# Re-ordering of the start-up schedule on the four compute engines, with extra warm-up matmuls and some target-row statistics moved into the main loop

A Trainium2 kernel in raw Bass, reviewed for correctness before it was run.

## The reference

~~~python
import numpy as np
import jax
import jax.numpy as jnp
def _softmax(x, axis=-1):
    return jax.nn.softmax(x, axis=axis)
def _gelu(x):
    return jax.nn.gelu(x, approximate=True)
def _silu(x):
    return jax.nn.silu(x)
def _sigmoid(x):
    return jax.nn.sigmoid(x)
def _layernorm(x, axis=-1, eps=1e-05):
    m = jnp.mean(x, axis=axis, keepdims=True)
    v = jnp.var(x, axis=axis, keepdims=True)
    return (x - m) / jnp.sqrt(v + eps)
def _scatter_add(tgt, idx, src, axis=0):
    return tgt.at[idx].add(src)
def _segment_sum(src, seg, n):
    return jax.ops.segment_sum(src, seg, n)
kernel_name = 'mk_adj_preln_d1_adj_r2_5029d9'
def setup_inputs(seed: int=0):
    np.random.seed(seed)
    _w = jnp.asarray
    def _rec_inputs():
        import jax
        import jax.numpy as jnp
        _gk = jax.random.key(seed)
        x = -0.0005207 + 1.001 * jax.random.normal(jax.random.fold_in(_gk, 1), (2048, 256), jnp.float32)
        _w = (1.0 + jnp.arange(2048, dtype=jnp.float32)) ** (-0.5)
        _w = _w / _w.mean()
        _pij = jnp.clip(0.00390625 * _w[:, None] * _w[None, :], 0.0, 1.0)
        _a = jax.random.uniform(jax.random.fold_in(_gk, 2), (2048, 2048)) < _pij
        adj = _a.astype(jnp.int32)
        _nm = jnp.ones((2048,), dtype=bool)
        nodemask = jnp.where(_nm, 1.0, 0.0).astype(jnp.int32)
        return (x, adj, nodemask)
    x, adj, nodemask = _rec_inputs()
    def _L0_gnn_setup():
        import jax, jax.numpy as jnp
        import numpy as np
        D = 256
        H = 8
        HD = D // H
        EPS = 1e-05
        NEG = -1e+30
        def layer_norm(x, scale, bias):
            mu = jnp.mean(x, axis=-1, keepdims=True)
            var = jnp.mean(jnp.square(x - mu), axis=-1, keepdims=True)
            return (x - mu) * jax.lax.rsqrt(var + EPS) * scale + bias
        key = jax.random.key(seed)
        ks = jax.random.split(key, 16)
        S = T = 2048
        inp = {'h_source': jax.random.normal(ks[0], (S, D), jnp.float32), 'h_target': jax.random.normal(ks[1], (T, D), jnp.float32), 'edge_mask': jax.random.randint(ks[2], (T, S), 0, 2, jnp.int32), 'source_mask': jnp.ones((S,), jnp.int32), 'target_mask': jnp.ones((T,), jnp.int32), 'ln1_scale': jnp.ones((D,), jnp.float32), 'ln1_bias': jnp.zeros((D,), jnp.float32), 'Wq': jax.random.normal(ks[3], (D, D), jnp.float32) / np.sqrt(D), 'bq': jnp.zeros((D,), jnp.float32), 'Wk': jax.random.normal(ks[4], (D, D), jnp.float32) / np.sqrt(D), 'bk': jnp.zeros((D,), jnp.float32), 'Wv': jax.random.normal(ks[5], (D, D), jnp.float32) / np.sqrt(D), 'bv': jnp.zeros((D,), jnp.float32), 'Wo': jax.random.normal(ks[6], (D, D), jnp.float32) / np.sqrt(D), 'bo': jnp.zeros((D,), jnp.float32), 'ln2_scale': jnp.ones((D,), jnp.float32), 'ln2_bias': jnp.zeros((D,), jnp.float32), 'W1': jax.random.normal(ks[7], (D, 4 * D), jnp.float32) / np.sqrt(D), 'W2': jax.random.normal(ks[8], (4 * D, D), jnp.float32) / np.sqrt(4 * D)}
        return inp
    _L0_gnn_all = _L0_gnn_setup()
    _L0_gnn_in = {k: v for k, v in _L0_gnn_all.items() if k in ('h_target', 'ln1_scale', 'ln1_bias', 'Wq', 'bq', 'Wk', 'bk', 'Wv', 'bv', 'Wo', 'bo', 'ln2_scale', 'ln2_bias', 'W1', 'W2')}
    del _L0_gnn_all
    return {'x': x, 'adj': adj, 'nodemask': nodemask, 'L0_gnn_h_target': _L0_gnn_in['h_target'], 'L0_gnn_ln1_scale': _L0_gnn_in['ln1_scale'], 'L0_gnn_ln1_bias': _L0_gnn_in['ln1_bias'], 'L0_gnn_Wq': _L0_gnn_in['Wq'], 'L0_gnn_bq': _L0_gnn_in['bq'], 'L0_gnn_Wk': _L0_gnn_in['Wk'], 'L0_gnn_bk': _L0_gnn_in['bk'], 'L0_gnn_Wv': _L0_gnn_in['Wv'], 'L0_gnn_bv': _L0_gnn_in['bv'], 'L0_gnn_Wo': _L0_gnn_in['Wo'], 'L0_gnn_bo': _L0_gnn_in['bo'], 'L0_gnn_ln2_scale': _L0_gnn_in['ln2_scale'], 'L0_gnn_ln2_bias': _L0_gnn_in['ln2_bias'], 'L0_gnn_W1': _L0_gnn_in['W1'], 'L0_gnn_W2': _L0_gnn_in['W2']}
def reference(x, adj, nodemask, L0_gnn_h_target, L0_gnn_ln1_scale, L0_gnn_ln1_bias, L0_gnn_Wq, L0_gnn_bq, L0_gnn_Wk, L0_gnn_bk, L0_gnn_Wv, L0_gnn_bv, L0_gnn_Wo, L0_gnn_bo, L0_gnn_ln2_scale, L0_gnn_ln2_bias, L0_gnn_W1, L0_gnn_W2):
    import jax
    import jax.numpy as jnp
    def _L0_gnn_ref(h_source, h_target, edge_mask, source_mask, target_mask, ln1_scale, ln1_bias, Wq, bq, Wk, bk, Wv, bv, Wo, bo, ln2_scale, ln2_bias, W1, W2):
        import jax, jax.numpy as jnp
        import numpy as np
        D = 256
        H = 8
        HD = D // H
        EPS = 1e-05
        NEG = -1e+30
        def layer_norm(x, scale, bias):
            mu = jnp.mean(x, axis=-1, keepdims=True)
            var = jnp.mean(jnp.square(x - mu), axis=-1, keepdims=True)
            return (x - mu) * jax.lax.rsqrt(var + EPS) * scale + bias
        smask = (source_mask == 1)[:, None]
        tmask = (target_mask == 1)[:, None]
        hs = layer_norm(h_source, ln1_scale, ln1_bias)
        ht = layer_norm(h_target, ln1_scale, ln1_bias)
        hs = jnp.where(smask, hs, 0.0)
        ht = jnp.where(tmask, ht, 0.0)
        T, S = (ht.shape[0], hs.shape[0])
        q = (ht @ Wq + bq).reshape(T, H, HD) / jnp.sqrt(jnp.float32(HD))
        k = (hs @ Wk + bk).reshape(S, H, HD)
        v = (hs @ Wv + bv).reshape(S, H, HD)
        logits = jnp.einsum('thd,shd->hts', q, k)
        logits = jnp.where(edge_mask[None] != 0, logits, NEG)
        probs = jax.nn.softmax(logits, axis=-1)
        ctx = jnp.einsum('hts,shd->thd', probs, v).reshape(T, D)
        attn = ctx @ Wo + bo
        attn = jnp.where(tmask, attn, 0.0)
        ht = ht + attn
        ht = layer_norm(ht, ln2_scale, ln2_bias)
        ht = jnp.where(tmask, ht, 0.0)
        ff = jax.nn.gelu(ht @ W1) @ W2
        return ht + ff
    h = jnp.maximum(_layernorm(x, axis=-1), 0.0)
    x = x + _L0_gnn_ref(h, L0_gnn_h_target, adj, nodemask, nodemask, L0_gnn_ln1_scale, L0_gnn_ln1_bias, L0_gnn_Wq, L0_gnn_bq, L0_gnn_Wk, L0_gnn_bk, L0_gnn_Wv, L0_gnn_bv, L0_gnn_Wo, L0_gnn_bo, L0_gnn_ln2_scale, L0_gnn_ln2_bias, L0_gnn_W1, L0_gnn_W2)
    return x
_drawn_inputs = setup_inputs
def setup_inputs(seed=0):
    import zlib
    import numpy as np
    out = dict(_drawn_inputs(seed))
    spreads = {'L0_gnn_ln1_scale': (1.0, 0.2),
     'L0_gnn_ln1_bias': (0.0, 0.1),
     'L0_gnn_bq': (0.0, 0.415),
     'L0_gnn_bk': (0.0, 0.8),
     'L0_gnn_bv': (0.0, 0.1),
     'L0_gnn_bo': (0.0, 0.1),
     'L0_gnn_ln2_scale': (1.0, 0.2),
     'L0_gnn_ln2_bias': (0.0, 0.1)}
    factors = {}
    for name, (base, spread) in spreads.items():
        noise = np.random.default_rng([zlib.crc32(name.encode()), seed]).standard_normal(out[name].shape)
        drawn = base * np.exp(spread * noise) if base else spread * noise
        out[name] = jnp.asarray(drawn.astype(out[name].dtype))
    for name, factor in factors.items():
        out[name] = (out[name] * factor).astype(out[name].dtype)
    return out
~~~

## The kernel before

This version passed the check below.

Parts that the change does not touch are left out, as marked.

~~~python
from contextlib import ExitStack
import concourse.bass as bass
from concourse import mybir
F32 = mybir.dt.float32
F16 = mybir.dt.float16
BF16 = mybir.dt.bfloat16
I32 = mybir.dt.int32
ALU = mybir.AluOpType
ACT = mybir.ActivationFunctionType
AX = mybir.AxisListType.X
P = 128
N = 2048
D = 256
H = 8
HD = D // H
F = 4 * D
NT = N // P
DC = D // P
FC = F // P
TB = 512
TT = TB // P
NTB = N // TB
HALF = N // 2
UNITS = NTB * H
STEPS = NT
PAIRS = 2 * TT
TILES = UNITS * STEPS
AHEAD = 5
SLOTS = 8
LEAD = 14
RAMP = PAIRS
FILL = 4
V_DVE = 3
ROWS = 3 * HD
SHIFT_ROW = ROWS
VW = 2 * HD + 1
VS = VW + 1
BIG = 1e30
EPS = 1e-5
INV_SQRT_HD = float(HD) ** -0.5
SHIFT_MAX = 65504.0
MEAN_W = 2.0 ** -11
DEAD_W = 2.0 ** -67
PLACE = 3 * 16
WIDE, UNREAD = 64, 20
GROUPS = ("t0", 0, 1, 2, 3)
SHIFT_STEP = 8
CT_AT = {(2, 2): 0, (2, 5): 1}
WO_AT = {(2, 11): 0, (3, 1): 1}
QT_AT = {(3, 5): 0, (3, 11): 1}
TARGET_STEPS = (8, 10, 13, 15)
QP_AT = {(4, 1): 0, (4, 11): 1}
HT_AT = {(5, 1): 0, (5, 4): 1}
MASK_DVE = [(1, 0), (2, 3), (2, 6), (3, 2), (3, 7), (4, 3), (4, 7), (5, 3)]
LOAD_AT = [0, 0, 1, 2, 2, 3, 4, 4]
FIRST_DVE = 6
SUM_AT = [(0, 3), (0, 11), (1, 5), (1, 11)]
NORM_AT = [(0, 7), (1, 1), (1, 7), (1, 12)]
NORM_STEPS = H // 2
HIGH_AT = [3, 4, 5, 6, 7, 12, 13, 14]
LOW_AT = [4, 5, 6, 7, 13, 14, 15, 21]
DVE_LO = [(10, 14)] + [(4, 9, 14) if u % H == 5 else (2, 6, 10, 14) for u in range(1, UNITS - 2)] + [tuple(range(1, STEPS, 2))] * 2
def head_of(r):
    return r % 2 * TT + r // 2
def aux_job(u, s):
    k, r = divmod(u, H)
    if s == SHIFT_STEP + (u == 0):
        return ("shift", u + 1) if u + 1 < UNITS else None
    if k + 1 < NTB and (r, s) in QT_AT:
# ... lines 70 to 85 left out
AUX = aux_numbers()
def early_pair(e):
    return e // PAIRS, e % TT, e % PAIRS // TT
def pairs_at(u, j):
    if u == 0:
        first = RAMP + FILL + (2 * j if j < 2 else j + 2)
        return range(first, first + (2 if j < 2 else 1))
    first = u * PAIRS + LEAD + j
# ... lines 94 to 101 left out
LO_DONE = lo_counts()
# ... lines 103 to 110 left out
def masks_dve(k, i):
    return min(i + 1, FIRST_DVE) if k == 0 else PAIRS * (k - 1) + FIRST_DVE + i + 1
def gnn_kernel(nc, x, adj, nodemask, h_target, ln1_scale, ln1_bias, Wq, bq, Wk, bk, Wv, bv, Wo, bo,
               ln2_scale, ln2_bias, W1, W2, out):
    with ExitStack() as top:
        def sb(name, shape, dt):
            return top.enter_context(nc.sbuf_tensor(name, shape, dt))
        def psum(name, shape, dt=F32):
            return top.enter_context(nc.psum_tensor(name, shape, dt))
        def sem(name):
            return top.enter_context(nc.semaphore(name))
        kT = sb("kT", [P, NTB, H, TB], F16)
        qT = sb("qT", [P, 2, H, TB], F16)
        v_sb = sb("v_sb", [P, NT, H, VS], F16)
        tgt = sb("tgt", [P, NT, D], F32)
        mask_nat = sb("mask_nat", [P, 2, TT, N], BF16)
        nT = sb("nT", [P, NTB, DC, TB], F32)
        w_f16 = sb("w_f16", [P, 4 * DC * F], F16)
        prob = sb("prob", [P, SLOTS, TB], F32)
        prob_lo = sb("prob_lo", [P, SLOTS, TB], F16)
        raw = sb("raw", [P, 2, TT * H * VW], F32)
        adj_in = sb("adj_in", [P, 2, HALF], I32)
        cT = sb("cT", [P, DC, TB], F32)
        nTq = sb("nTq", [P, 2, DC, TB], F32)
        q_stage = sb("q_stage", [P, 2, DC, TB], F16)
        wq = sb("wq", [P, DC, D], F32)
        wo = sb("wo", [P, DC, D], F32)
        ident32 = sb("ident32", [P, P], F32)
        identb = sb("identb", [P, P], BF16)
        nidentb = sb("nidentb", [P, P], BF16)
        ident16 = sb("ident16", [P, P], F16)
# ... lines 142 to 147 left out
        rden = sb("rden", [P, TT * H], F32)
        node_f = sb("node_f", [P, NT], F32)
        node_b = sb("node_b", [P, NT], BF16)
        node_i = sb("node_i", [NT, P], I32)
        node_r = sb("node_r", [NT, P], F32)
        vec_r = sb("vec_r", [NT, P], F32)
        cols = sb("cols", [P, 10, DC], F32)
        big = sb("big", [P, 3], F32)
        st_x = sb("st_x", [P, NT, 6], F32)
        mv_x = sb("mv_x", [P, NT, 2], F32)
        mv_z = sb("mv_z", [P, NT, 2], F32)
# ... lines 159 to 262 left out
        def mask_ready(eng, k, h):
            eng.wait_ge(mask_dve, masks_dve(k, h * TT + TT - 1))
            if k == 0 and h == 1:
                eng.wait_ge(mask_pool, PAIRS - FIRST_DVE)
        def masks_free(eng, k):
            if k == 1:
# ... lines 269 to 273 left out
        with nc.Block() as block:
            @block.sync
            def _(sp):
                def rows(dram, c):
                    return dram[c * TB:(c + 1) * TB, :].rearrange("(t p) d -> p t d", p=P)
                def load_adj(k, i):
                    h, t = half_of(i)
                    slot, use = adj_use(k, i)
                    if k > 0:
                        kk, ii = (k, i - 2) if i >= 2 else (k - 1, i + PAIRS - 2)
                        sp.wait_ge(mask_dve, masks_dve(kk, ii if kk > 0 else i))
                    sp.dma_start(adj_home(k, i), adj[k * TB + t * P:k * TB + (t + 1) * P, h * HALF:(h + 1) * HALF]).then_inc(
                        adj_here[slot], 16)
                def place(dst, stage, g, part, r, done):
# ... lines 288 to 339 left out
                for g in range(2, TT):
                    place_q(0, range(g, g + 1))
                    for c in range(NTB):
                        place_k(c, range(g, g + 1))
                sp.wait_ge(v_ready, NT // 2)
                sp.wait_ge(feat_done, DC)
                for i, (dst, w) in enumerate(((w1, W1), (w2, W2))):
# ... lines 347 to 365 left out
                for i in range(4):
                    sp.wait_ge(stored[i], NT // 4 * 16)
            @block.tensor
            def _(pe):
                def mm(dst, w, m, start, stop, **more):
                    return nc.tensor.matmul(dst, w, m, start=start, stop=stop, **more)
                def turn_rows(g):
# ... lines 373 to 377 left out
                    for c in range(DC):
# ... lines 379 to 383 left out
                        last.then_inc(tp_ready, 1)
                def project(g):
                    what = GROUPS[g]
                    if what == "t0":
# ... lines 388 to 394 left out
                    for m in range(DC):
# ... lines 396 to 403 left out
                        last.then_inc(kq_ready, 1)
                def values(i):
                    bank = value_bank(i)
                    if i == 0:
# ... lines 408 to 420 left out
                    last.then_inc(v_ready, 1)
                def early_scores(e, i):
                    u, t, half = early_pair(e)
                    k, h = divmod(u, H)
# ... lines 425 to 441 left out
                def scores(n):
# ... lines 443 to 454 left out
                    for t in range(TT):
                        mm(score[n % 2][:, t * P:(t + 1) * P], mask_nat[:, k % 2, t, m * P:(m + 1) * P], nidentb[:, :],
                           t == 0, False, skip_group_check=True)
                    last = mm(score[n % 2][:, :], kT[0:ROWS + 1, m // TT, h, m % TT * P:(m % TT + 1) * P],
                              q_block(k)[0:ROWS + 1, h, :], False, True, skip_group_check=True)
                    last.then_inc(score_ready, 1)
                def context(n):
                    u, m = divmod(n, STEPS)
                    if m == 0:
                        if u == 0:
                            pe.wait_ge(mean_done, 2)
                            value_read(pe, V_DVE - 1)
                            pe.wait_ge(v_lo_pool, NT // 2 - V_DVE)
                            pe.wait_ge(zeroed, 2)
                        else:
# ... lines 470 to 472 left out
                    if m == STEPS - 1:
                        mm(ctx_v, dead_w[:, :], mean_v[:, head_of(u % H), 0:VW].unsqueeze(1).to_broadcast([P, TT, VW]), False, False,
                           skip_group_check=True)
                    v_h = v_sb[:, m, head_of(u % H), 0:VW]
                    for t in range(TT):
                        part = slice(t * P, (t + 1) * P)
                        mm(ctx_v[:, t, :], prob_hi(n % SLOTS)[:, part], v_h, m == 0 and t == 0, False, skip_group_check=True)
                        last = mm(ctx_v[:, t, :], prob_lo[:, n % SLOTS, part], v_h, False, m == STEPS - 1, skip_group_check=True)
                    last.then_inc(ctx_done, 1)
                def aux_free(job):
                    if AUX[job] > 0:
                        pe.wait_ge(aux_done, AUX[job])
                def shift_row(u):
                    pe.wait_ge(shift_ready, u + 1)
                    if u == 0:
                        value_read(pe, 5)
                    aux_free(("shift", u))
                    for t in range(TT):
                        last = mm(aux[0:SHIFT_ROW + 1, t * P:(t + 1) * P], shift[:, t, :], ident16[:, :], True, True)
                    last.then_inc(aux_ready, 1)
                def mean_values():
                    pe.wait_ge(feat_done, DC)
                    value_read(pe, 4)
                    for c in range(DC):
                        last = mm(ctx[:, 0:D], feat_all[:, c:c + 1].to_broadcast([P, P]), wkv[:, 1, c, :], c == 0, c == DC - 1)
                    last.then_inc(mean_ready, 1)
                def turn_context(k, c):
# ... lines 500 to 504 left out
                def out_row(k, t):
# ... lines 506 to 508 left out
                    for c in range(DC):
                        mm(dst, cT[:, c, t * P:(t + 1) * P], wo[:, c, :], c == 0, False, skip_group_check=True)
                    for c in range(DC):
                        last = mm(dst[:, c * P:(c + 1) * P], nTq[:, k % 2, c, t * P:(t + 1) * P], ident32[:, :], False,
                                  c == DC - 1, skip_group_check=True)
                    if t % 2 == 1:
                        last.then_inc(aux_ready, 1)
# ... lines 516 to 521 left out
                def queries(k, m, c):
                    if c == 0:
                        aux_free(("qp", k, m))
                    last = mm(aux[:, :], wq[:, c, m * P:(m + 1) * P], nTq[:, k % 2, c, :], c == 0, c == DC - 1)
                    if c == DC - 1:
                        last.then_inc(aux_ready, 1)
# ... lines 528 to 533 left out
                pe.wait_ge(vec_in, PAIRS * 16)
                nc.tensor.transpose(ctx[:, 0:NT], vec_r[:, :], ident32[0:NT, 0:NT]).then_inc(turned, 1)
                pe.wait_ge(node_01, 1)
                nc.tensor.transpose(aux[:, 0:NT], node_r[:, :], ident32[0:NT, 0:NT]).then_inc(turned, 1)
                pe.wait_ge(node_ready, 1)
                for n in range(NT):
                    bank = early[n // PAIRS]
                    last = mm(bank[:, n % PAIRS * P:(n % PAIRS + 1) * P], node_b[:, n:n + 1].to_broadcast([P, P]), identb[:, :],
                              True, True)
                    if n % PAIRS == PAIRS - 1:
                        last.then_inc(bc_ready, 1)
                pe.wait_ge(wo_in, 16)
                for m in range(DC):
                    for c in range(DC):
                        last = mm(ctx[:, m * WIDE:(m + 1) * WIDE], wo[:, c, m * P:(m + 1) * P], BV[:, c:c + 1].to_broadcast([P, WIDE]), c == 0, c == DC - 1)
                last.then_inc(bias_mm, 1)
                for i in range(UNREAD):
                    mm(score[1][:, 0:P], identb[:, :], identb[:, :], True, True)
                turn_rows(0)
                pe.wait_ge(wq_scaled, 1)
                pe.wait_ge(res_b, 1)
                for m in range(DC):
                    for c in range(DC):
                        last = mm(aux[:, m * WIDE:(m + 1) * WIDE], wq[:, c, m * P:(m + 1) * P], BO[:, c:c + 1].to_broadcast([P, WIDE]), c == 0, c == DC - 1)
                last.then_inc(bias_mm, 1)
                turn_rows(1)
                project(0)
                project(1)
                turn_rows(2)
                values(0)
                turn_rows(3)
                project(2)
                values(1)
                turn_rows(4)
                project(3)
                values(2)
                for i in range(2):
                    early_scores(0, i)
                project(4)
                for e in range(1, RAMP + 2):
                    for i in range(2):
                        early_scores(e, i)
                    if e + 2 < NT // 2:
                        values(e + 2)
                shift_row(0)
                for n in range(AHEAD):
                    scores(n)
                    if n in (1, 3):
                        for i in range(2):
                            early_scores(RAMP + 2 + n // 2, i)
                mean_values()
                for u in range(UNITS):
                    k, r = divmod(u, H)
                    for s in range(STEPS):
                        n = u * STEPS + s
                        if n + AHEAD < TILES:
                            scores(n + AHEAD)
                        todo = pairs_at(u, s // 2)
                        for e in todo[:-1]:
                            if s % 2 == 0:
                                for i in range(2):
                                    early_scores(e, i)
                        for e in todo[-1:]:
                            early_scores(e, s % 2)
                        if aux_job(u, s) == ("shift", u + 1):
                            shift_row(u + 1)
                        if k + 1 < NTB:
                            if (r, s) in QT_AT:
                                turn_targets(k + 1, QT_AT[r, s])
# ... lines 603 to 616 left out
                def up_products(k, f):
# ... lines 618 to 627 left out
                    for i, (w, h, c) in enumerate(terms):
                        last = mm(up[f % 2][:, :], w[:, c, f * P:(f + 1) * P], h[:, c, :], i == 0, i == len(terms) - 1)
                    last.then_inc(up_ready, 1)
                def down_products(k):
# ... lines 632 to 634 left out
                    for t in range(TT):
# ... lines 636 to 640 left out
                        for i, (a, w, f) in enumerate(terms):
                            last = mm(row[t % 2], a[:, k % 2, f, part], w[:, f, :], i == 0, i == len(terms) - 1)
                        last.then_inc(down_ready, 1)
                def turn_block(k):
# ... lines 645 to 672 left out
            def _(act):
# ... lines 674 to 680 left out
                def last_sources():
                    act.wait_ge(rstd_done, NTB)
                    for n in range((NTB - 1) * TT, NT):
                        affine(src[:, n, :], src[:, n, :], rstd_z[:, n:n + 1], neg_z[:, n:n + 1]).then_inc(xh_last, 1)
                def rectify(c):
# ... lines 686 to 689 left out
                def deviation(c):
                    act.wait_ge(var_z, c + 1)
                    part = slice(c * TT, (c + 1) * TT)
                    nc.scalar.activation(std_z[:, part], std_z[:, part], ACT.Sqrt).then_inc(std_done, 1)
                def target_deviation(k):
                    act.wait_ge(var_t, TT * (k + 1))
                    part = slice(k * TT, (k + 1) * TT)
                    nc.scalar.activation(rstd_t[:, part], mv_t[:, part, 1], ACT.Sqrt, bias=eps_c).then_inc(std_t_done, 1)
                def features(g):
                    what = GROUPS[g]
                    for c in range(DC):
# ... lines 701 to 706 left out
                        affine(dst, score[c][:, :], LN1_G[:, c:c + 1], bias[:, c:c + 1]).then_inc(nT_done, 1)
                def high_parts(g):
                    what = GROUPS[g]
                    for m in range(DC):
# ... lines 711 to 717 left out
                def feature_sum(c):
                    act.wait_ge(nT_masked, DC * NTB)
                    nc.scalar.activation(unread[:, c, :, :], nT[:, :, c, :], ACT.Copy, accum_out=feat_all[:, c:c + 1]).then_inc(feat_done, 1)
                def high_values(i):
                    act.wait_ge(v_ready, i + 1)
                    if i >= V_DVE:
# ... lines 724 to 729 left out
                def exponential(n):
# ... lines 731 to 733 left out
                    elif n == 0:
                        act.wait_ge(mask_dve, FIRST_DVE)
                        act.wait_ge(mask_pool, PAIRS - FIRST_DVE)
                    nc.scalar.activation(prob[:, n % SLOTS, :], score[n % 2][:, :], ACT.Exp).then_inc(exp_done, 1)
                def job_here(*job):
# ... lines 739 to 799 left out
                def weight_high(i):
                    act.wait_ge(w_in[i // 4], 16)
                    w, hi, j = (w1, w1_hi, i) if i < 4 else (w2, w2_hi, i - 4)
                    flat = [a.rearrange("p c n -> p (c n)")[:, j * TB:(j + 1) * TB] for a in (hi, w)]
                    nc.scalar.activation(flat[0], flat[1], ACT.Copy).then_inc(w_hi, 1)
                def normed_high(k, c, bank):
                    if k > 0:
                        act.wait_ge(h_lo, DC * (k - 1) + c + 1)
                    else:
                        act.wait_ge(w_lo, 4)
                    read, count = (h_done, DC * (k - 1) + c + 1) if k > 0 else (aux_done, AUX["hT", 0, c] + 1)
                    affine(h_full[:, c, :], bank, LN2_G[:, c:c + 1], LN2_B[:, c:c + 1]).then_inc(read, 1)
                    act.wait_ge(read, count)
                    nc.scalar.activation(h_bufs[k % 2][:, 0, c, :], h_full[:, c, :], ACT.Copy).then_inc(h_hi, 1)
                act.wait_ge(made, 5)
                nc.scalar.activation(warm_c, eps_c, ACT.Sqrt).then_inc(act_link, 1)
                rectify(0)
                target_deviation(0)
                for i in range(2):
                    act.wait_ge(bc_ready, i + 1)
                    nc.scalar.activation(node_bc[:, i * HALF:(i + 1) * HALF], early[i][:, :], ACT.Copy).then_inc(bc_done, 1)
                deviation(0)
                features(0)
                rectify(1)
                features(1)
                rectify(2)
                deviation(1)
                high_parts(0)
                rectify(3)
                deviation(2)
                high_parts(1)
                features(2)
                deviation(3)
                last_sources()
                high_values(0)
                features(3)
                high_parts(2)
                high_values(1)
                features(4)
                high_parts(3)
                for k in range(1, 3):
                    target_deviation(k)
                nc.scalar.activation(warm_c, eps_c, ACT.Exp).then_inc(act_link, 1)
                high_values(2)
                high_parts(4)
                feature_sum(0)
                high_values(3)
                high_values(4)
                feature_sum(1)
                for i in range(5, NT // 2):
                    high_values(i)
                negated(0)
                row_out(0)
                for n in range(AHEAD):
                    exponential(n)
                mean_high()
                for u in range(UNITS):
                    k, r = divmod(u, H)
                    for s in range(STEPS):
                        n = u * STEPS + s
                        if s == 0 and u > 0:
                            context_out(u - 1)
                        if n + AHEAD < TILES:
                            exponential(n + AHEAD)
                        job = aux_job(u, s + 2)
                        if job == ("shift", u + 1):
                            negated(u + 1)
                        if aux_job(u, s - 1) == ("shift", u + 1):
                            row_out(u + 1)
                        if s == 6 and u in HIGH_AT:
                            weight_high(HIGH_AT.index(u))
                        if k + 1 < NTB:
                            if r == 2 and s in TARGET_STEPS:
                                target_norm(k + 1, TARGET_STEPS.index(s))
                            if (r, s - 1) in QT_AT:
                                query_features(k + 1, QT_AT[r, s - 1])
                            if (r, s - 2) in QP_AT:
                                if QP_AT[r, s - 2] == 0:
                                    for g in range(TT):
                                        act.wait_ge(q_placed[g], PLACE * (k + 1))
                                query_high(k + 1, QP_AT[r, s - 2])
                        if k > 0:
                            for part in range(NORM_STEPS):
                                if (r, s - part) in NORM_AT:
                                    context_norm(k - 1, NORM_AT.index((r, s - part)), part)
                            if (r, s - 1) in CT_AT:
                                context_T(k - 1, CT_AT[r, s - 1])
                            if (r, s - 2) in WO_AT:
                                rows_out(k - 1, WO_AT[r, s - 2])
                            if r == 4 and s == 1:
                                row_deviation(k - 1, lead_width(k - 1))
                            if r == 5 and s in (2, 4, 7, 11):
                                second_norm(k - 1, (2, 4, 7, 11).index(s))
                        if k == NTB - 1:
# ... lines 894 to 933 left out
            def _(dve):
# ... lines 935 to 942 left out
                def stats_of(dst, mv, tile, first):
# ... lines 944 to 948 left out
                    return last
                def target_stats(k):
                    dve.wait_ge(tgt_in[k], 16)
                    stats_of(st_t, mv_t, lambda t: tgt[:, k * TT + t, :], k * TT).then_inc(var_t, TT)
# ... lines 953 to 969 left out
                def second_scale(c):
# ... lines 971 to 973 left out
                    nc.vector.scalar_tensor_tensor(out=neg_z[:, part], in0=mv_z[:, part, 0], scalar=-1.0, in1=rstd_z[:, part],
                                                   op0=ALU.mult, op1=ALU.mult).then_inc(rstd_done, 1)
                def low_parts(g):
                    what = GROUPS[g]
                    for m in range(DC):
# ... lines 979 to 981 left out
                        nc.vector.scalar_tensor_tensor(out=lo, in0=proj_bank(g, m), scalar=bias[:, m:m + 1], in1=hi,
                                                       op0=ALU.add, op1=ALU.subtract).then_inc(kq_lo, 1)
                def low_values(i):
                    dve.wait_ge(v_hi, i + 1)
                    bank = value_bank(i).rearrange("p (t h d) -> p t h d", t=2, h=H)
# ... lines 987 to 989 left out
                def mean_low():
                    dve.wait_ge(mean_hi, 1)
                    nc.vector.scalar_tensor_tensor(out=mean_v[:, :, HD:2 * HD], in0=ctx[:, 0:D].rearrange("p (h d) -> p h d", h=H),
                                                   scalar=MEAN_W, in1=mean_v[:, :, 0:HD], op0=ALU.mult,
                                                   op1=ALU.subtract).then_inc(mean_done, 1)
                def make_mask(k, i):
                    slot, use = adj_use(k, i)
                    dve.wait_ge(adj_here[slot], 16 * use)
                    if k > 0 and i == 0:
                        masks_free(dve, k)
                    nc.vector.tensor_scalar(mask_half(k, i), adj_home(k, i), 0.0, BIG, ALU.is_equal, ALU.mult).then_inc(mask_dve, 1)
                def maxima(e):
                    u, t, half = early_pair(e)
                    k = u // H
# ... lines 1004 to 1006 left out
                    if e >= 2:
                        dve.wait_ge(max_done, e - 1)
                    dve.nop(nofuse=True)
                    nc.vector.tensor_tensor_reduce(out=early[e % 2][:, :], in0=early[e % 2][:, :],
                                                   in1=mask_nat[:, k % 2, t, half * HALF:(half + 1) * HALF], scale=1.0,
                                                   scalar=half_max[:, u % 2, 0, t:t + 1] if half else -SHIFT_MAX,
# ... lines 1013 to 1055 left out
                nc.vector.tensor_scalar(node_r[:, :], node_i[:, :], 1.0, None, ALU.is_equal).then_inc(node_01, 1)
                first_stats(0)
                dve.wait_ge(turned, 2)
                nc.vector.tensor_copy(cols[:, 0:PAIRS, :].rearrange("p v c -> p (v c)"), ctx[:, 0:NT])
                nc.vector.tensor_copy(node_f[:, :], aux[:, 0:NT])
                nc.vector.tensor_copy(node_b[:, :], aux[:, 0:NT]).then_inc(node_ready, 1)
                target_stats(0)
                target_norm(0)
                second_stats(0)
                second_scale(0)
                dve.wait_ge(bias_mm, 1)
                link(nc.vector.tensor_tensor(BO, wide(ctx), BO, ALU.add))
                nc.vector.tensor_tensor(RES_B, BO, LN1_B, ALU.add).then_inc(res_b, 1)
                dve.wait_ge(wq_in, 16)
                nc.vector.tensor_scalar(wq[:, :, :], wq[:, :, :], INV_SQRT_HD, None, ALU.mult).then_inc(wq_scaled, 1)
                first_stats(1)
                dve.wait_ge(bias_mm, 2)
                nc.vector.scalar_tensor_tensor(out=Q_B, in0=BQ, scalar=INV_SQRT_HD, in1=wide(aux), op0=ALU.mult,
                                               op1=ALU.subtract).then_inc(q_b, 1)
                first_stats(2)
                second_stats(1)
                second_scale(1)
                first_stats(3)
                second_stats(2)
                second_scale(2)
                second_stats(3)
                second_scale(3)
                low_parts(0)
                low_parts(1)
                low_values(0)
                target_stats(1)
                low_parts(2)
                target_stats(2)
                low_values(1)
                for i in range(2):
                    make_mask(0, i)
                low_parts(3)
                for i in range(2, TT):
                    make_mask(0, i)
                maxima(0)
                low_values(2)
                low_parts(4)
                maxima(1)
                make_mask(0, 4)
                maxima(2)
                make_mask(0, 5)
                for e in range(3, RAMP + 1):
                    maxima(e)
                for e in range(RAMP + 1, RAMP + FILL):
                    maxima(e)
                mean_low()
                for u in range(UNITS):
                    k, r = divmod(u, H)
                    for j in range(PAIRS):
                        for s in (2 * j - 1, 2 * j):
                            if k == NTB - 1 and (r, s - 2) in HT_AT:
                                normed_low(0, HT_AT[r, s - 2])
                            if k + 1 < NTB and (r, s - 3) in QP_AT:
                                query_low(k + 1, QP_AT[r, s - 3])
                        for n in lo_here(u, j):
                            low_part(n)
                        for e in pairs_at(u, j):
                            maxima(e)
                        if u == 0 and j in (4, 5):
                            target_norm(j - 3)
                        if k + 1 < NTB and (r, j) in MASK_DVE:
                            make_mask(k + 1, MASK_DVE.index((r, j)))
                        if k > 0:
                            if r == 0 and j == 1:
                                denominators(k - 1)
                            if r == 2 and j < TT and k == 1:
                                next_stats(NTB - 1, j)
                            if r == 3 and 3 <= j < 3 + TT:
                                lead_stats(k - 1, j - 3, j == 2 + TT)
                            if r == 4 and j == 2:
                                lead_scale(k - 1, lead_width(k - 1))
                def gelu_low(k, f):
                    dve.wait_ge(g_hi_done, FC * k + f + 1)
                    nc.vector.tensor_tensor(g_lo[:, k % 2, f, :], gelu[:, f % 2, :], g_hi[:, k % 2, f, :],
                                            ALU.subtract).then_inc(g_lo_done, 1)
                def block_low(k):
                    for c in range(DC):
                        normed_low(k, c)
                def shifted_rows(k):
                    if k == 0:
                        dve.wait_ge(xin_in, 16)
                        dve.wait_ge(rows_in, 32)
                    for t in range(TT):
# ... lines 1144 to 1187 left out
            def _(pool):
# ... lines 1189 to 1204 left out
                def target_norm(t):
                    pool.wait_ge(rstd_t_done, 1)
                    affine(tgt[:, t, :], rstd_t[:, t:t + 1], neg_t[:, t:t + 1]).then_inc(xh_tgt, 1)
                def drop_sources(c):
                    for d in range(DC):
                        pool.wait_ge(nT_done, DC * (c + 1) + d + 1)
                        nc.gpsimd.tensor_tensor(nT[:, c, d, :], nT[:, c, d, :], node_bc[:, c * TB:(c + 1) * TB],
                                                ALU.mult).then_inc(nT_masked, 1)
                def make_mask(i):
                    pool.wait_ge(adj_here[i], 16)
                    nc.gpsimd.tensor_scalar(mask_half(0, i), adj_home(0, i), 0.0, BIG, ALU.is_equal, ALU.mult).then_inc(mask_pool, 1)
                def low_values(i):
                    pool.wait_ge(v_hi, i + 1)
                    full = v_full[:, i % 2, :].rearrange("p (t h d) -> p t h d", t=2, h=H)
# ... lines 1219 to 1222 left out
                    r = raw_of(k)[:, t, :, :]
                    nc.gpsimd.tensor_tensor(r[:, :, 0:HD], r[:, :, 0:HD], r[:, :, HD:2 * HD], ALU.add).then_inc(csum_done, 1)
                def weight_low(i):
                    pool.wait_ge(w_hi, i + 1)
                    lo, w, hi = (a.rearrange("p c n -> p (c n)")[:, i % 4 * TB:(i % 4 + 1) * TB]
                                 for a in ((w1_lo, w1, w1_hi) if i < 4 else (w2_lo, w2, w2_hi)))
                    nc.gpsimd.tensor_tensor(lo, w, hi, ALU.subtract).then_inc(w_lo, 1)
                nc.gpsimd.memset(ones16[:, :], 1.0).then_inc(made, 1)
                nc.gpsimd.memset(dead_w[:, :], DEAD_W).then_inc(made, 1)
                for m in (ident32, identb, nidentb, ident16):
                    last = nc.gpsimd.memset(m[:, :], 0.0)
                link(last)
                for m, one in ((identb, 1.0), (ident32, 1.0), (nidentb, -1.0), (ident16, 1.0)):
                    last = nc.gpsimd.affine_select(out=m[:, :], in_=m[:, :], compare_op=ALU.not_equal, fill=one, base=0,
                                                   pattern=[[-1, P]], channel_multiplier=1)
                last.then_inc(made, 1)
                nc.gpsimd.memset(big_c, BIG).then_inc(made, 1)
                nc.gpsimd.memset(eps_c, EPS).then_inc(made, 1)
                for t in range(TT):
                    target_norm(t)
                source_norm(0)
                pool.wait_ge(bc_done, 2)
                drop_sources(0)
                source_norm(1)
                source_norm(2)
                drop_sources(1)
                drop_sources(2)
                drop_sources(3)
                nc.gpsimd.memset(v_sb[:, :, :, 2 * HD:VS], 1.0).then_inc(zeroed, 1)
                nc.gpsimd.memset(shift[:, :, :], 0.0).then_inc(zeroed, 1)
                nc.gpsimd.memset(mean_v[:, :, 2 * HD:VS], 1.0).then_inc(mean_done, 1)
                for i in range(FIRST_DVE, PAIRS):
                    make_mask(i)
                for i in range(V_DVE, NT // 2):
                    low_values(i)
                for u in range(UNITS):
                    k, r = divmod(u, H)
                    for m in range(STEPS):
                        if m not in DVE_LO[u]:
                            low_part(u * STEPS + m)
                        if k > 0 and (r, m) in SUM_AT:
                            context_sum(k - 1, SUM_AT.index((r, m)))
                        if m == 12 and u in LOW_AT:
                            weight_low(LOW_AT.index(u))
                for t in range(TT):
                    context_sum(NTB - 1, t)
                pool.wait_ge(rows_in, 32)
                for k in range(NTB):
                    if k == 0:
                        pool.wait_ge(aux_ready, AUX["hT", 0, 1] + 1)
# ... lines 1273 to 1282 left out
_INS = ["x", "adj", "nodemask", "L0_gnn_h_target", "L0_gnn_ln1_scale", "L0_gnn_ln1_bias", "L0_gnn_Wq", "L0_gnn_bq",
        "L0_gnn_Wk", "L0_gnn_bk", "L0_gnn_Wv", "L0_gnn_bv", "L0_gnn_Wo", "L0_gnn_bo", "L0_gnn_ln2_scale",
        "L0_gnn_ln2_bias", "L0_gnn_W1", "L0_gnn_W2"]
def kernel(**inputs):
# ... lines 1287 to 1292 left out
    for name in _INS:
        a = np.ascontiguousarray(inputs[name])
        arrays[f"in_{name}"] = a
        args.append(nc.dram_tensor(f"in_{name}", a.shape, mb.dt.from_np(a.dtype), kind="ExternalInput").ap())
    out = nc.dram_tensor("out_y", (N, D), mb.dt.from_np(np.dtype("float32")), kind="ExternalOutput").ap()
# ... lines 1298 to 1301 left out
~~~

## The change

The start-up phase is re-ordered so the PE array stays busy and early score pairs begin sooner. Key projection 2 goes ahead of the next transposes behind 24 unread warm-up matmuls, two early pairs precede projection 4, and value products follow the pairs. ScalarE, VectorE and GpSimd queues are shuffled to match, with adjacency masks 4 and 5 made close to their first use. Statistics for target block 1 move behind `maxima(9)`, those for block 2 move into unit 0, and the roots and norms of both move into unit 1.

~~~diff
--- before.py
+++ after.py
@@ -41,9 +41,9 @@
 SHIFT_MAX = 65504.0
 MEAN_W = 2.0 ** -11
 DEAD_W = 2.0 ** -67
 PLACE = 3 * 16
-WIDE, UNREAD = 64, 20
+WIDE, UNREAD, UNREAD_LATER = 64, 20, 24
 GROUPS = ("t0", 0, 1, 2, 3)
 SHIFT_STEP = 8
 CT_AT = {(2, 2): 0, (2, 5): 1}
 WO_AT = {(2, 11): 0, (3, 1): 1}
@@ -560,23 +560,26 @@
                 project(0)
                 project(1)
                 turn_rows(2)
                 values(0)
+                for i in range(UNREAD_LATER):
+                    mm(early[1][:, TB:TB + P], identb[:, :], identb[:, :], True, True)
+                project(2)
                 turn_rows(3)
-                project(2)
                 values(1)
                 turn_rows(4)
                 project(3)
-                values(2)
-                for i in range(2):
-                    early_scores(0, i)
-                project(4)
-                for e in range(1, RAMP + 2):
+                for e in range(2):
                     for i in range(2):
                         early_scores(e, i)
-                    if e + 2 < NT // 2:
-                        values(e + 2)
-                shift_row(0)
+                project(4)
+                for e in range(2, RAMP + 2):
+                    if e == RAMP + 1:
+                        shift_row(0)
+                    for i in range(2):
+                        early_scores(e, i)
+                    if e < NT // 2:
+                        values(e)
                 for n in range(AHEAD):
                     scores(n)
                     if n in (1, 3):
                         for i in range(2):
@@ -825,24 +828,22 @@
                 rectify(2)
                 deviation(1)
                 high_parts(0)
                 rectify(3)
+                features(2)
                 deviation(2)
                 high_parts(1)
-                features(2)
+                high_values(0)
                 deviation(3)
                 last_sources()
-                high_values(0)
+                high_parts(2)
                 features(3)
-                high_parts(2)
                 high_values(1)
                 features(4)
                 high_parts(3)
-                for k in range(1, 3):
-                    target_deviation(k)
                 nc.scalar.activation(warm_c, eps_c, ACT.Exp).then_inc(act_link, 1)
+                high_parts(4)
                 high_values(2)
-                high_parts(4)
                 feature_sum(0)
                 high_values(3)
                 high_values(4)
                 feature_sum(1)
@@ -865,8 +866,11 @@
                         if job == ("shift", u + 1):
                             negated(u + 1)
                         if aux_job(u, s - 1) == ("shift", u + 1):
                             row_out(u + 1)
+                        if u == 1 and s == 3:
+                            for b in (1, 2):
+                                target_deviation(b)
                         if s == 6 and u in HIGH_AT:
                             weight_high(HIGH_AT.index(u))
                         if k + 1 < NTB:
                             if r == 2 and s in TARGET_STEPS:
@@ -1076,33 +1080,33 @@
                 second_stats(1)
                 second_scale(1)
                 first_stats(3)
                 second_stats(2)
+                low_parts(0)
                 second_scale(2)
                 second_stats(3)
                 second_scale(3)
-                low_parts(0)
                 low_parts(1)
                 low_values(0)
+                make_mask(0, 0)
+                low_parts(2)
+                for i in range(1, TT):
+                    make_mask(0, i)
+                low_values(1)
+                low_parts(3)
+                maxima(0)
+                maxima(1)
+                low_parts(4)
+                maxima(2)
+                low_values(2)
+                maxima(3)
+                for i in range(TT, FIRST_DVE):
+                    make_mask(0, i)
+                    maxima(i)
+                for e in range(FIRST_DVE, RAMP + 2):
+                    maxima(e)
                 target_stats(1)
-                low_parts(2)
-                target_stats(2)
-                low_values(1)
-                for i in range(2):
-                    make_mask(0, i)
-                low_parts(3)
-                for i in range(2, TT):
-                    make_mask(0, i)
-                maxima(0)
-                low_values(2)
-                low_parts(4)
-                maxima(1)
-                make_mask(0, 4)
-                maxima(2)
-                make_mask(0, 5)
-                for e in range(3, RAMP + 1):
-                    maxima(e)
-                for e in range(RAMP + 1, RAMP + FILL):
+                for e in range(RAMP + 2, RAMP + FILL):
                     maxima(e)
                 mean_low()
                 for u in range(UNITS):
                     k, r = divmod(u, H)
@@ -1115,9 +1119,11 @@
                         for n in lo_here(u, j):
                             low_part(n)
                         for e in pairs_at(u, j):
                             maxima(e)
-                        if u == 0 and j in (4, 5):
+                        if u == 0 and j == 3:
+                            target_stats(2)
+                        if u == 1 and j in (4, 5):
                             target_norm(j - 3)
                         if k + 1 < NTB and (r, j) in MASK_DVE:
                             make_mask(k + 1, MASK_DVE.index((r, j)))
                         if k > 0:
@@ -1243,10 +1249,10 @@
                 source_norm(0)
                 pool.wait_ge(bc_done, 2)
                 drop_sources(0)
                 source_norm(1)
+                drop_sources(1)
                 source_norm(2)
-                drop_sources(1)
                 drop_sources(2)
                 drop_sources(3)
                 nc.gpsimd.memset(v_sb[:, :, :, 2 * HD:VS], 1.0).then_inc(zeroed, 1)
                 nc.gpsimd.memset(shift[:, :, :], 0.0).then_inc(zeroed, 1)
~~~

## The check

The check is the build for the chip, then a run in the instruction-level simulator with its race detector on. The run must end, and the outputs must be finite and agree with the reference within bounds. The ways it can end:

A. it passes
B. a data race: two accesses to the same memory (SBUF, PSUM or DRAM) that nothing orders, a PSUM bank conflict among them
C. a semaphore race: a wait that different increments can meet, or an increment or clear that is not ordered with a wait and can change what the wait sees
D. deadlock or hang: instructions wait on each other for ever, whether the build finds the cycle, the simulator stops, or the run times out
E. NaN or inf turns up in an output or on the way
F. wrong values: finite, but they differ from the reference by more than the check allows
G. a read of memory that was never written or still holds another tile's data, or an access out of bounds
H. the build refuses the kernel: no space, an operand or instruction that the hardware rules do not allow, or a check of the builder such as low-precision accumulation
I. the chip stops the program with an error

## The review, before the run

Every engine runs its own queue in order, so each re-ordering must be checked against waits the diff does not touch.

**GpSimd, ScalarE and PE up to projection 3.** `drop_sources(1)` now precedes `source_norm(2)`. It waits `nT_done` 5 and 6, which `features(2)` gives. That needs `turn_rows(2)`, hence `source_norm(1)`, which is earlier in the GpSimd queue. `features(2)` before `deviation(2)` is fine, because `turn_rows(2)` needs only `second_scale(1)`. `low_parts(0)` before `second_scale(2)` needs `high_parts(0)`, which is earlier on ScalarE. `project(2)` before `turn_rows(3)` needs chunk 1 masked. No cycle.

**Values.** `values(2)` to `values(7)` are each still issued once, in order. `high_parts(4)` before `high_values(2)` matches the PE order. `low_values(2)` sits after `maxima(2)`, and `values(2)` follows `early_scores(2)`. Consistent.

**Shift row.** `shift_row(0)` now precedes `early_scores(9)`. It needs ScalarE's `negated(0)`, hence maxima 0 to 7 and `high_values(7)`. All of these precede pair 9 in their queues. Safe.

**Target statistics.** `var_t` reaches 8 after `target_stats(1)` and 12 at unit 0, j=3. ScalarE takes the roots at unit 1, s=3, and VectorE uses them at unit 1, j=4 and 5. The first ScalarE consumer is unit 2, s=8. Ordered. The additional Sqrt/Exp table switches cost time only.

**Warm-up matmuls.** `mm(early[1][:, TB:TB + P], ...)` has no wait of its own. The node broadcast was read from that bank before `features(0)`. Safety then depends on `proj_bank`, which is not shown. If projection 0 or 1 lives there, this is a race with its readers. `project(4)` after `early_scores(1)` depends on the same map.

**Masks on VectorE: least trust.** The old order made masks 0 to 3 before `maxima(0)`, and masks 4 and 5 before `maxima(3)`. All six VectorE masks therefore existed before `maxima(4)`, the first pair of the second half. The new order is:

`for i in range(TT, FIRST_DVE): make_mask(0, i); maxima(i)`

So `maxima(4)` is issued with only masks 0 to 4 made, and `mask_dve` is at 5.

By data alone that suffices. `early_pair(4)` is u=0, t=0, half=1, and it reads only mask half 4. The wait, however, appears to be per half:

`eng.wait_ge(mask_dve, masks_dve(k, h * TT + TT - 1))`

For k=0, h=1 this is `masks_dve(0, 7) = min(8, 6) = 6`. `mask_ready` takes an engine as argument. `maxima` must wait for GpSimd's masks 6 and 7 somehow, and `mask_ready` carries that `mask_pool` wait. Three lines of `maxima` are not shown. They fit a wait for the pair plus a conditional `mask_ready(dve, k, half)`. A separate per-pair `mask_dve` wait and guarded `mask_pool` wait would need more room.

If so, `maxima(4)` waits for `mask_dve >= 6`. The sixth increment comes from `make_mask(0, 5)`, which is behind it in the same VectorE queue. No other engine increments `mask_dve`; GpSimd uses `mask_pool`.

VectorE then stops for ever. `max_done` stays at 4, so PE stops at `early_scores(6)`, which needs pair 4's maximum. `negated(0)` never runs, `shift_row(0)` is never reached and the run cannot end. The first half escapes because `range(1, TT)` completes all four of its masks before `maxima(0)`.

**Numerics and shapes.** No arithmetic, layout or dtype changes. The warm-up product is [128,128] in one bank with start and stop both true, and nothing should read it.

Chances: A 19%, B 12%, C 2%, D 61%, E 1%, F 3%, G 1%, H 1%, I 0%.

Forecast: D

## The result

The version deadlocked.

~~~text
DeadlockException: Deadlock detected!
simulate(): machine quiescent with 52 timeline(s) still parked — deadlock:
  core 0 I-10245: parked on SemWait { wait: SyncWait { sync_type: semaphore, id: 175, ant_name: Some("v_ready"), wait_mode: sem_ge_imm, wait_value: Some(7), wait_reg: None }, receive_overhead_ns: 4 }
  core 0 I-12687: parked on SemWait { wait: SyncWait { sync_type: semaphore, id: 180, ant_name: Some("mask_dve"), wait_mode: sem_ge_imm, wait_value: Some(6), wait_reg: None }, receive_overhead_ns: 11 }
  core 0 I-14415: parked on SemWait { wait: SyncWait { sync_type: semaphore, id: 176, ant_name: Some("v_hi"), wait_mode: sem_ge_imm, wait_value: Some(7), wait_reg: None }, receive_overhead_ns: 35 }
  core 0 I-14417: parked on DeviceAcquire { device: Engine { engine: Pool, component: WAIT_STAGE }, role: OTHER, parts: DeviceParts { mask: 65535, mode: 0 } }
  core 0 I-14419: parked on DeviceAcquire { device: Engine { engine: Pool, component: WAIT_STAGE }, role: OTHER, parts: DeviceParts { mask: 65535, mode: 0 } }
  core 0 I-14421: parked on DeviceAcquire { device: Engine { engine: Pool, component: WAIT_STAGE }, role: OTHER, parts: DeviceParts { mask: 65535, mode: 0 } }
  core 0 I-14423: parked on DeviceAcquire { device: Engine { engine: Pool, component: WAIT_STAGE }, role: OTHER, parts: DeviceParts { mask: 65535, mode: 0 } }
  core 0 I-14425: parked on DeviceAcquire { device: Engine { engine: Pool, component: WAIT_STAGE }, role: OTHER, parts: DeviceParts { mask: 65535, mode: 0 } }
  core 0 I-14427: parked on DeviceAcquire { device: Engine { engine: Pool, component: WAIT_STAGE }, role: OTHER, parts: DeviceParts { mask: 65535, mode: 0 } }
  core 0 I-14429: parked on DeviceAcquire { device: Engine { engine: Pool, component: WAIT_STAGE }, role: OTHER, parts: DeviceParts { mask: 65535, mode: 0 } }
  core 0 I-14431: parked on DeviceAcquire { device: Engine { engine: Pool, component: WAIT_STAGE }, role: OTHER, parts: DeviceParts { mask: 65535, mode: 0 } }
  core 0 I-14439: parked on DeviceAcquire { device: Engine { engine: Pool, component: ISSUE_QUEUE }, role: OTHER, parts: DeviceParts { mask: 65535, mode: 0 } }
  core 0 I-158: parked on SemWait { wait: SyncWait { sync_type: semaphore, id: 175, ant_name: Some("v_ready"), wait_mode: sem_ge_imm, wait_value: Some(8), wait_reg: None }, receive_overhead_ns: 0 }
  core 0 I-509: parked on DeviceAcquire { device: Engine { engine: PE, component: WAIT_STAGE }, role: OTHER, parts: DeviceParts { mask: 65535, mode: 0 } }
  core 0 I-509: parked on
~~~

## The repair

A later version passed the same check. Against the failing version:

~~~diff
--- before.py
+++ after.py
@@ -1092,23 +1092,22 @@
                 for i in range(1, TT):
                     make_mask(0, i)
                 low_values(1)
                 low_parts(3)
                 maxima(0)
                 maxima(1)
                 low_parts(4)
                 maxima(2)
                 low_values(2)
+                make_mask(0, 4)
                 maxima(3)
-                for i in range(TT, FIRST_DVE):
-                    make_mask(0, i)
-                    maxima(i)
-                for e in range(FIRST_DVE, RAMP + 2):
+                make_mask(0, 5)
+                for e in range(TT, RAMP + 2):
                     maxima(e)
                 target_stats(1)
                 for e in range(RAMP + 2, RAMP + FILL):
                     maxima(e)
                 mean_low()
                 for u in range(UNITS):
                     k, r = divmod(u, H)
                     for j in range(PAIRS):
                         for s in (2 * j - 1, 2 * j):
~~~

## Why

The fault is the order of masks and maxima on VectorE:

`for i in range(TT, FIRST_DVE):`
`    make_mask(0, i)`
`    maxima(i)`

With `TT` = 4 and `FIRST_DVE` = 6, the VectorE queue runs `make_mask(0, 4)`, `maxima(4)`, `make_mask(0, 5)`, `maxima(5)`. `early_pair(4)` gives unit 0, t = 0, half = 1. Pair 4 is thus the first pair of the second half.

By data, pair 4 reads only mask half 4. The helper `mask_ready` waits for a whole half: `eng.wait_ge(mask_dve, masks_dve(k, h * TT + TT - 1))`. For k = 0 and h = 1 this is `masks_dve(0, 7)`, which is min(8, 6) = 6. The first half gives `masks_dve(0, 3)` = 4, and masks 0 to 3 are all made before `maxima(0)`.

In code order, then, the waiter is `maxima(4)`, and the holder is `make_mask(0, 5)`, which comes later in the same queue. At the wait only masks 0 to 4 precede it, so `mask_dve` can be at most 5. The wait asks for 6. The sixth increment is behind it, and GpSimd cannot supply it because its masks increment `mask_pool`.

The message agrees. One instruction is parked on `mask_dve` with `wait_value: Some(6)`. It is on VectorE by elimination. `v_ready` 8 is SP's `sp.wait_ge(v_ready, NT // 2)`. `v_ready` 7 is ScalarE's `high_values(6)`. `v_hi` 7 is GpSimd's `low_values(6)`. PE's entry has id 509, and the ids rise in the order of the engine blocks, so 12687 lies between ScalarE's 10245 and GpSimd's 14415, where VectorE's block stands.

The value also picks the pair. A per-pair wait in `maxima(4)` would be `masks_dve(0, 4)` = 5, and `maxima(5)` comes after the mask that supplies the sixth count.

The rest follows. `early[e % 2]` makes pair 6 reuse pair 4's buffer, and pair 4's maximum never finishes. PE's order is `early_scores(5)`, `values(5)`, `early_scores(6)`, `values(6)`. ScalarE passed `v_ready` 6 and waits for 7, so `values(5)` finished and `values(6)` did not. This fits PE standing at `early_scores(6)`. ScalarE, GpSimd and SP wait behind that.

The repair puts `make_mask(0, 4)` before `maxima(3)` and `make_mask(0, 5)` after it, then runs `for e in range(TT, RAMP + 2): maxima(e)`. All six VectorE masks now precede `maxima(4)`, so its wait of 6 can be met. This is a cure: the wait is unchanged and its producers come first.

What the cure needs is `make_mask(0, 5)` ahead of `maxima(4)`. Placing `make_mask(0, 4)` ahead of `maxima(3)`, rather than after it, is not needed for that. The merged loop issues the same pairs 4 to 9. A wait per pair inside `maxima` might also break the cycle; not run.

The repair touches nothing else. The warm-up matmuls into `early[1]`, the new places of `project(2)`, `project(4)` and `shift_row(0)`, the ScalarE and GpSimd orders and the later target statistics all remain in the version that passed. They have nothing to do with this failure.

Not settled: the wait lines inside `maxima` are left out, so that it calls `mask_ready` is inferred from the value 6. The list is cut off at PE, so PE's own wait is not seen. The message does not print the current value of `mask_dve`.

## On a chip

Yes: the chip would hang as well, because VectorE's queue is strict FIFO and the only increment that satisfies the wait stands behind it. This rests on the code order, on the strict FIFO that the Trainium skill's page "PSUM — Partial Sum Buffer" states for VectorE, and on its page "Debugging Trainium Hangs", which lists an unsatisfiable set of semaphore waits as a cause of a hang; no run on a chip is shown.

## The review in hindsight

The review was right about the place, the wait value and the letter. The deciding step was to set data need against the wait: pair 4 "reads only mask half 4", yet `masks_dve(0, 7) = min(8, 6) = 6`, with the sixth increment "behind it in the same VectorE queue". The message shows exactly that semaphore and that value, and the parked `v_ready` 7 fits the predicted stop of PE at `early_scores(6)`.

One link was weak. That `maxima` uses the per-half wait was supported in part by how much would fit in three left-out lines, which is a guess about layout. The firmer support was in view, and the review names most of it: `mask_ready` takes an engine and a half, and the old order made all six VectorE masks before the first second-half pair.

The suspicion about the warm-up matmuls in `early[1]` could not be closed from the code in view. The repaired version keeps them and passes with the race detector on.

## What to carry to other kernels

When producers and consumers on one in-order engine are interleaved more finely, recompute the value each consumer waits for and count the increments placed ahead of it in that same queue. A wait may cover a whole group, here a half of the masks, although the consumer reads one member. A later producer of that group then deadlocks its own engine. An order that looks right by data need still has to be checked against the wait as written.
